# Selective state-space layer, then attention layer, both with routed experts

A Trainium2 kernel in raw Bass, and a series of changes to it. Each change is traced through the code, then its result is given.

The first layer runs a 16-state selective scan for each of four batches. ACT builds the decays in `dA`, the PE spreads B into PSUM banks 0 and 1 and C into banks 2 and 3, DVE multiplies and scans into `hs`, DVE and Pool share the product with C in `hc`, and the PE adds the states into banks 4 to 7. The buffers `dA`, `hs`, `hc` and `c_sb` have two copies each, picked by the parity of the step; the second layer projects queries and keys, scores attention and interleaves eight gated experts with it. Each engine runs its own program, and only counting semaphores such as `scanned`, `b_used`, `c_used`, `c_ready`, `hc_ready` and `summed` order them. Those counts run across all batches, and several start above zero so that the first steps pass.

## The inputs

The reference program's inputs, by name, type and shape:

~~~text
L0_attn_x: float32 [4, 1024, 128]
L0_attn_W_in: float32 [512, 128]
L0_attn_conv_w: float32 [256, 1, 4]
L0_attn_conv_b: float32 [256]
L0_attn_W_x: float32 [32, 256]
L0_attn_W_dt: float32 [256, 256]
L0_attn_b_dt: float32 [256]
L0_attn_A_log: float32 [16]
L0_attn_D_param: float32 [256]
L0_attn_W_out: float32 [128, 256]
L0_attn_ln_g: float32 [256]
L0_attn_ln_b: float32 [256]
L0_ffn_wg: float32 [128, 8]
L0_ffn_W: float32 [8, 128, 128]
L0_ffn_b: float32 [8, 128]
L1_attn_Wq: float32 [128, 128]
L1_attn_bq: float32 [128]
L1_attn_Wk: float32 [128, 128]
L1_attn_bk: float32 [128]
L1_attn_Wv: float32 [128, 128]
L1_attn_bv: float32 [128]
L1_attn_Wo: float32 [128, 128]
L1_attn_bo: float32 [128]
L1_ffn_gate_w: float32 [128, 8]
L1_ffn_w1: float32 [8, 128, 512]
L1_ffn_w2: float32 [8, 512, 128]
~~~

## The kernel

This version passes the check below. Parts that the changes do not touch are left out, as marked.

~~~python
from contextlib import ExitStack
import numpy as np
import concourse.bass as bass
from concourse import mybir
F32 = mybir.dt.float32
BF16 = mybir.dt.bfloat16
I32 = mybir.dt.int32
ALU = mybir.AluOpType
ACT = mybir.ActivationFunctionType
AX_X = mybir.AxisListType.X
P = 128
B, T, D = 4, 1024, 128
NBLK = T // P
HALF = T // 2
DI, NH2 = 256, 2
NS = 16
TAPS = 4
E = 8
CAP0 = B * T // E
K1 = 2 * T // E
H, HD = 16, 8
HG = 4
HID = 512
EPS = 1e-5
PARTS = 96
LOWEST = float(np.finfo(np.float32).min)
ONE_BITS = 29
def mixed_layers(nc, t, out):
    with ExitStack() as ctx:
        def sb(name, shape, dt=F32, stack=ctx):
            return stack.enter_context(nc.sbuf_tensor(name, shape, dt))
        def sem(name):
            return ctx.enter_context(nc.semaphore(name))
        ps = ctx.enter_context(nc.psum_tensor("ps", [P, 8, HALF], F32))
        def banks(b, n, parts=P):
            return ps[0:parts, b:b + n, :].rearrange("p b c -> p (b c)")
        def over(ap, axis, n):
            v = ap.unsqueeze(axis)
            shape = list(v.shape)
            shape[axis] = n
            return v.broadcast_to(shape)
# ... lines 42 to 152 left out
        parts_dram = nc.dram_tensor("parts_dram", (2, 3, P, T), BF16, kind="Internal").ap()
        top_dram = nc.dram_tensor("top_dram", (3, H * NBLK, P), BF16, kind="Internal").ap()
        sems = {}
        def S(name):
            if name not in sems:
                sems[name] = sem(name)
            return sems[name]
# ... lines 160 to 167 left out
        N_LOADS = 16 * len(loads)
# ... lines 169 to 171 left out
            (q_op[72:PARTS], t["q_tail"]), (k_op[72:PARTS], t["k_tail"]),
        ]
        N_LOADS1 = 16 * len(loads1)
        TOP_AHEAD = 4
        HALF_AHEAD = 2
        HID_AHEAD = 16
        DVE_PART = 3 * T // 4
        EXP_AHEAD = 5
        TILE = (0, 1, 2, 0, 1, 2, 0, 1)
        LAG = (2, 2, 5, 3, 3, 3, 3, 3)
        conv_b, b_dt, ln_g, ln_b, d_par = (chan[:, i, :] for i in range(5))
        def y_ps(c):
            return ps[:, 4:8, :].rearrange("p (h c) t -> p c h t", c=2)[:, c]
        def alone(engine):
            engine.sem_inc(S("passed"), 1)
        cols = [slice(c * HALF, (c + 1) * HALF) for c in range(2)]
        block = ctx.enter_context(nc.Block())
        @block.sync
        def _(sp):
            for b in range(B):
                sp.dma_start(x_all[:, b], t["x"][b].rearrange("(k p) d -> p k d", p=P)).then_inc(S("x_loaded"), 16)
            for dst, src in loads:
                sp.dma_start(dst, src).then_inc(S("w_loaded"), 16)
            sp.wait_ge(S("probs_ready"), 2)
            for dst, src in loads1:
                sp.dma_start(dst, src).then_inc(S("w1_loaded"), 16)
            def store_parts(b, i):
                sp.wait_ge(S("qk_parts_ready"), 2 * b + i + 1)
                sp.dma_start(parts_dram[i].rearrange("j p t -> p j t"), qk_parts[i]).then_inc(S(f"parts_stored{i}"), 16)
            sp.sem_inc(S(f"ops_loaded{H // 2}"), 1)
            def first_weights(b):
                for e in range(2):
                    sp.wait_ge(S("hid_used"), 8 * (b * E + e) - 8 + HID_AHEAD)
                    sp.dma_start(w1[e][:], t["w1"][e]).then_inc(S(f"expert_loaded{e}"), 16)
                    sp.dma_start(w2[e][:], t["w2"][e].rearrange("(m p) d -> p m d", p=P)).then_inc(S(f"expert_loaded{e}"), 16)
            def sequence(b, more):
                sp.wait_ge(S("pv_done"), b * 32 + 2)
                sp.dma_start(q_op[72:75], t["q_tail"][0:3]).then_inc(S("ops_loaded0"), 16)
                def load_ops(op, i, h0):
                    hh = slice(h0, h0 + H // 2)
                    for j in range(9):
# ... lines 213 to 239 left out
            sequence(B - 1, False)
            sp.wait_ge(S("stored"), 16 * B)
        @block.gpsimd
        def _(pool):
            pool.wait_ge(S("w_loaded"), N_LOADS)
            for k in range(TAPS):
                i = nc.gpsimd.tensor_tensor(w_tap[:, k, :], w_in[:, 0:DI], tap_b[:, k, :], ALU.mult)
            i.then_inc(S("taps_ready"), 1)
            pool.sem_inc(S("hc_ready"), 2)
            def times_c(i, n):
                pool.wait_ge(S("scanned"), n + 3)
                pool.wait_ge(S("c_ready"), n + 2)
                pool.wait_ge(S("summed"), n + 1)
                nc.gpsimd.tensor_tensor(hc[i][:, 0, DVE_PART:], hs[i][:, 0, DVE_PART:], c_sb[i][:, DVE_PART:], ALU.mult)
                nc.gpsimd.tensor_tensor(hc[i][:, 1], hs[i][:, 1], c_sb[i][:], ALU.mult).then_inc(S("hc_ready"), 1)
            with pool.Fori(0, B) as b:
                for n, h in enumerate((1, 0)):
                    pool.wait_ge(S("u1_ready"), 2 * b + n + 1)
                    nc.gpsimd.tensor_tensor(hc[0][:, h], hs[1][:, h], dA[0][:, h], ALU.subtract).then_inc(S("lost_ready"), 1)
                with pool.Fori(0, NS // 2) as s2:
                    for i in range(2):
                        times_c(i, b * NS + s2 * 2 + i)
            with pool.Fori(0, B) as b:
                pool.wait_ge(S("acc_zero"), b + 1)
                alone(pool)
                with pool.Fori(0, E) as e:
                    for c in range(2):
                        n = (b * E + e) * 2 + c
                        pool.wait_ge(S("weighted_ready"), n + 2)
                        pool.wait_ge(S("acc_done"), n + 2)
                        nc.gpsimd.tensor_tensor(acc[:, cols[c]], acc[:, cols[c]], weighted, ALU.add).then_inc(S("acc_done"), 1)
        @block.scalar
        def _(act):
            A = nc.scalar.activation
            act.wait_ge(S("w_loaded"), N_LOADS)
            A(a_exp[:], a_log[:], ACT.Exp).then_inc(S("a_exp_ready"), 1)
            act.sem_inc(S("c_ready"), 1)
            act.wait_ge(S("setup"), 1)
            def norms(n):
                act.wait_ge(S("var_ready"), n + 1)
                A(std[:], mv[:, :, 1], ACT.Sqrt, bias=eps_col[:]).then_inc(S("std_ready"), 1)
                for b in range(B):
                    act.wait_ge(S("xnT_ps"), n * B + b + 1)
                    A(xnT_all[:, b, TAPS - 1:], banks(2 * (b % 3), 2), ACT.Copy).then_inc(S("xnT_ready"), 1)
                act.wait_ge(S("lg_ready"), n + 1)
                A(ex[:], lg[:], ACT.Exp).then_inc(S("ex_ready"), 1)
            def decay(i, s, n):
                act.wait_ge(S("scanned"), n + 1)
                act.wait_ge(S("dt_seen"), 1)
                A(dA[i][:, :, 1:], dt_[:, :, 1:], ACT.Exp, scale=a_neg[:, bass.ds(s, 1)]).then_inc(S("decay_ready"), 1)
            def keep_c(i, n):
                act.wait_ge(S("c_ps"), n + 1)
                act.wait_ge(S("hc_ready"), n + 1)
                A(c_sb[i][:], banks(2, 2), ACT.Copy).then_inc(S("c_ready"), 1)
            def front(b):
                act.wait_ge(S("conv_ps"), 2 * b + 1)
                A(xc[:, 0, :], banks(0, 2), ACT.Silu, bias=conv_b[:, 0:1]).then_inc(S("xc_ready"), 1)
                act.wait_ge(S("gateT_ps"), b + 1)
                A(gateT[:], banks(6, 2, E), ACT.Copy)
                A(gparts[:], banks(6, 2, PARTS), ACT.Copy).then_inc(S("part1"), 1)
                act.wait_ge(S("conv_ps"), 2 * b + 2)
                A(xc[:, 1, :], banks(4, 2), ACT.Silu, bias=conv_b[:, 1:2]).then_inc(S("xc_ready"), 1)
                act.wait_ge(S("rest_ready"), 2 * b + 1)
                A(gparts[32:64, :], rest[32:64, :], ACT.Copy)
                A(mid[64:96, :], rest[64:96, :], ACT.Copy).then_inc(S("part2"), 1)
            def middle(b):
                for n, h in enumerate((1, 0)):
                    act.wait_ge(S("dt_ps"), 2 * b + 2)
                    if h == 0:
                        act.wait_ge(S("relu_ready"), 2 * b + 1)
                    A(dt_[:, h, :], banks(2 + 2 * h, 2), ACT.Abs, bias=b_dt[:, h:h + 1]).then_inc(S("abs_ready"), 1)
                for n, h in enumerate((1, 0)):
                    act.wait_ge(S("abs_ready"), 2 * b + n + 1)
                    A(dA[0][:, h], dt_[:, h], ACT.Exp, scale=-1.0).then_inc(S("u_ready"), 1)
                for n, h in enumerate((1, 0)):
                    act.wait_ge(S("u_ready"), 2 * b + n + 1)
                    A(dA[1][:, h], dA[0][:, h], ACT.Ln, bias=1.0).then_inc(S("ln_ready"), 1)
                act.wait_ge(S("bc_ps"), b + 1)
                A(bc[:], banks(0, 2, PARTS), ACT.Copy).then_inc(S("part1"), 1)
                for h in range(NH2):
                    i = A(skip[:, h, :], xc[:, h, :], ACT.Identity, scale=d_par[:, h:h + 1], bias=ln_b[:, h:h + 1])
                i.then_inc(S("skip_ready"), 1)
                act.wait_ge(S("rest_ready"), 2 * b + 2)
                A(bc[32:64, :], rest[32:64, :], ACT.Copy)
                A(mid[64:96, :], rest[64:96, :], ACT.Copy).then_inc(S("part2"), 1)
                act.wait_ge(S("dt_ready"), 2 * b + 2)
                for i in range(2):
                    decay(i, i, b * NS + i)
                act.wait_ge(S("ffn_done"), b * E + E + 2)
                A(s_gT[:], banks(6, 2), ACT.Silu).then_inc(S("s_g_ready"), 1)
                for i in range(2):
                    keep_c(i, b * NS + i)
                with act.Fori(1, NS // 2) as s2:
                    for i in range(2):
                        decay(i, s2 * 2 + i, b * NS + s2 * 2 + i)
                        keep_c(i, b * NS + s2 * 2 + i)
            def tail(b):
                act.wait_ge(S("summed"), b * NS + NS + 2)
                for c in range(2):
                    A(hs[0][:, :, cols[c]], y_ps(c), ACT.Copy).then_inc(S("y_ready"), 1)
                for c in range(2):
                    act.wait_ge(S("yc_ready"), 2 * b + c + 1)
                    A(dA[0][:, :, cols[c]], hs[1][:, :, cols[c]], ACT.Square).then_inc(S("sq_ready"), 1)
                for c in range(2):
                    act.wait_ge(S("yvar_ps"), 2 * b + c + 1)
                    A(c_sb[0][:, cols[c]], ps[:, 2 + c, :], ACT.Ln, bias=eps_col[:]).then_inc(S("lnvar"), 1)
                for c in range(2):
                    act.wait_ge(S("lnvar"), 2 * b + c + 1)
                    A(c_sb[1][:, cols[c]], c_sb[0][:, cols[c]], ACT.Exp, scale=-0.5).then_inc(S("yrstd_ready"), 1)
                for c in range(2):
                    act.wait_ge(S("z_ps"), 2 * b + c + 1)
                    A(zs[:, :, cols[c]], y_ps(c), ACT.Silu).then_inc(S("zs_ready"), 1)
            norms(0)
            front(0)
            with act.Fori(0, B - 1) as b:
                middle(b)
                tail(b)
                front(b + 1)
            middle(B - 1)
            tail(B - 1)
# ... lines 360 to 364 left out
            def first_gates(b):
                act.wait_ge(S("gpadT_ps"), b + 1)
                A(gparts1[:], banks(4, 2, PARTS), ACT.Copy).then_inc(S("gpart1"), 1)
            def second_gates(b):
                act.wait_ge(S("grest_ready"), b + 1)
                A(gparts1[32:64, :], grest[32:64, :], ACT.Copy)
                A(gmid[64:96, :], grest[64:96, :], ACT.Copy).then_inc(S("gpart2"), 1)
            def first_part(b, i):
                act.wait_ge(S("rot_ready"), 2 * b + i + 1)
                A(qk_parts[i][:, 0, :], rot[0], ACT.Copy).then_inc(S("qk_part1"), 1)
            def second_part(b, i):
                act.wait_ge(S("qk_rest"), 2 * b + i + 1)
                A(qk_parts[i][:, 1, :], rot[1], ACT.Copy).then_inc(S("qk_part2"), 1)
            def middle(b):
                def half_out(h, k):
# ... lines 380 to 382 left out
                    A(half_sb[k % 4], ps[:, 3 + k % 2, :], ACT.Copy).then_inc(S("s_half"), 1)
                def expert(n, between):
                    for c in range(2):
                        act.wait_ge(S("gate1_ps"), 2 * n + c + 1)
                        act.wait_ge(S("acc_done"), 2 * n + c + 1)
                        A(gate_sb[c], ps[:, 5 + c, :], ACT.Copy).then_inc(S("gate_sb_ready"), 1)
                        between(c, 0)
                        for q in range(4):
                            u = 8 * n + 4 * c + q
                            act.wait_ge(S("hid_ps"), u + 1)
                            act.wait_ge(S("hid_used"), u - 3 + HID_AHEAD)
                            A(hid[q], ps[:, 5 + (c + 1 + q) % 2, :], ACT.Gelu_apprx_tanh).then_inc(S("hid_ready"), 1)
                            between(c, q + 1)
                def qk_between(c, step):
                    if c == 0 and step == 2:
                        first_part(b, 1)
                    if c == 0 and step == 4:
                        second_part(b, 1)
                def nothing(c, step):
                    pass
                expert(b * E, qk_between)
                expert(b * E + 1, nothing)
                with act.Fori(1, E // 2 - 1) as e2:
                    for i in range(2):
                        def halves_between(c, step):
                            for u in ((), range(2), range(2, 6), range(6, 10), range(10, 16))[step]:
                                half_out(e2 * 8 - 8 + i * 4 + c * 2 + u // NBLK, u % NBLK)
# ... lines 410 to 438 left out
            def tail(b, more):
                if more:
                    first_gates(b + 1)
                A(acc_bf[:], acc[:], ACT.Copy).then_inc(S("acc_bf_ready"), 1)
                act.wait_ge(S("acc_bf_ready"), b + 1)
                A(silu_bf[:], acc_bf[:], ACT.Silu).then_inc(S("silu_ready"), 1)
                act.wait_ge(S("attT_ps"), b + 1)
                A(attT[:], banks(6, 2), ACT.Copy).then_inc(S("attT_ready"), 1)
                if more:
                    act.wait_ge(S("silu_ready"), b + 1)
                    second_gates(b + 1)
                    first_part(b + 1, 0)
                act.wait_ge(S("s1_ps"), b + 1)
                A(s1T[:], banks(4, 2), ACT.Identity, bias=b_qk[:, 4:5]).then_inc(S("s1_ready"), 1)
                if more:
                    second_part(b + 1, 0)
# ... lines 455 to 460 left out
                tail(b, True)
            middle(B - 1)
            tail(B - 1, False)
        @block.vector
        def _(dve):
            V = nc.vector
            V.memset(eps_col[:], EPS)
            V.memset(ones_bf[:], 1.0)
            V.memset(zeros_bf[:], 0.0)
            V.memset(mean_w[:], 1.0 / DI)
            V.memset(xnT_all[:, :, 0:TAPS - 1], 0.0)
            V.memset(gate0[:], 0.0)
            dve.wait_ge(S("a_exp_ready"), 1)
            V.tensor_scalar(a_neg[:], a_exp[:], -1.0, None, ALU.mult).then_inc(S("setup"), 1)
            dve.sem_inc(S("scanned"), 2)
            dve.sem_inc(S("b_used"), 1)
            dve.sem_inc(S("c_used"), 1)
            dve.sem_inc(S("parts_ready"), 1)
            dve.sem_inc(S("dt_seen"), 1)
            dve.sem_inc(S("x1_ready"), 1)
            dve.wait_ge(S("x_loaded"), 16 * B)
            def norms(n):
                tokens = x_all[:].rearrange("p b k d -> p (b k) d")
                for k in range(B * NBLK):
                    i = V.bn_stats(bn[:, k, :], tokens[:, k, :])
                i.then_inc(S("stats_ready"), 1)
                dve.wait_ge(S("stats_ready"), n + 1)
                for k in range(B * NBLK):
                    i = V.bn_aggr(mv[:, k, :], bn[:, k, :])
                i.then_inc(S("var_ready"), 1)
                dve.wait_ge(S("std_ready"), n + 1)
                V.reciprocal(rstd[:], std[:]).then_inc(S("rstd_ready"), 1)
                dve.wait_ge(S("rstd_ready"), n + 1)
                for b in range(B):
                    if n * B + b >= 2:
                        dve.wait_ge(S("xnT_ps"), n * B + b - 1)
                    for k in range(NBLK):
                        r = b * NBLK + k
                        i = V.tensor_scalar(xn[b % 2][:, k, :], x_all[:, b, k, :], mv[:, r, 0:1], rstd[:, r:r + 1],
                                            ALU.subtract, ALU.mult)
                    i.then_inc(S("xn_ready"), 1)
            def router(n, result):
# ... lines 503 to 505 left out
                dve.wait_ge(S("m8_ready"), n + 1)
                V.tensor_tensor(lg[:], logits, over(m8[:], 2, E), ALU.subtract).then_inc(S("lg_ready"), 1)
                dve.wait_ge(S("ex_ready"), n + 1)
                V.tensor_reduce(s8[:], ex[:], AX_X, ALU.add).then_inc(S("s8_ready"), 1)
                dve.wait_ge(S("s8_ready"), n + 1)
                V.reciprocal(r8[:], s8[:]).then_inc(S("r8_ready"), 1)
                dve.wait_ge(S("r8_ready"), n + 1)
                V.tensor_tensor(result, ex[:], over(r8[:], 2, E), ALU.mult).then_inc(S("probs_ready"), 1)
                dve.wait_ge(S("probs_ready"), n + 1)
            def second_parts(parts, bank, n):
                dve.wait_ge(S("part1"), n + 1)
                dve.wait_ge(S("parts_ready"), n + 1)
                V.tensor_tensor(rest[:], banks(bank, 2, PARTS), parts[:], ALU.subtract).then_inc(S("rest_ready"), 1)
            def third_parts(parts, n):
                dve.wait_ge(S("rest_ready"), n + 1)
                dve.wait_ge(S("part2"), n + 1)
                V.tensor_tensor(parts[64:96, :], rest[64:96, :], mid[64:96, :], ALU.subtract).then_inc(S("parts_ready"), 1)
            def times_c(i, n):
                dve.wait_ge(S("c_ready"), n + 2)
                dve.wait_ge(S("summed"), n + 1)
                dve.wait_ge(S("scanned"), n + 3)
                V.tensor_tensor(hc[i][:, 0, 0:DVE_PART], hs[i][:, 0, 0:DVE_PART], banks(2, 2)[:, 0:DVE_PART],
                                ALU.mult).then_inc(S("c_used"), 1)
            def scan_step(i, n, first=False):
                dve.wait_ge(S("b_ps"), n + 1)
                dve.wait_ge(S("hc_ready"), n + 1)
                dve.wait_ge(S("c_used"), n)
                V.tensor_tensor(hs[i][:], xc[:], over(banks(0, 2), 1, NH2), ALU.mult).then_inc(S("b_used"), 1)
                if not first:
                    times_c(1 - i, n - 1)
                dve.wait_ge(S("b_used"), n + 2)
                dve.wait_ge(S("decay_ready"), n + 1)
                h = hs[i][:].rearrange("p h t -> p (h t)")
                V.tensor_tensor_scan(h, dA[i][:].rearrange("p h t -> p (h t)"), h, 0.0,
                                     ALU.mult, ALU.add).then_inc(S("scanned"), 1)
            norms(0)
            dve.wait_ge(S("w_loaded"), N_LOADS)
            router(0, probs0[:])
            V.tensor_reduce(pmax[:], probs0[:], AX_X, ALU.max).then_inc(S("pmax_ready"), 1)
            dve.wait_ge(S("pmax_ready"), 1)
            V.tensor_tensor(eqw[:], probs0[:], over(pmax[:], 2, E), ALU.is_equal).then_inc(S("eq_ready"), 1)
            dve.wait_ge(S("eq_ready"), 1)
            V.tensor_tensor(eqw[:], eqw[:], over(rank_w[:], 1, B * NBLK), ALU.mult).then_inc(S("eqw_ready"), 1)
            dve.wait_ge(S("eqw_ready"), 1)
            V.tensor_reduce(first[:], eqw[:], AX_X, ALU.max).then_inc(S("first_ready"), 1)
            dve.wait_ge(S("first_ready"), 1)
            V.tensor_tensor(choice_bf[:], eqw[:], over(first[:], 2, E), ALU.is_equal).then_inc(S("choice_ready"), 1)
            V.tensor_tensor(choice[:], eqw[:], over(first[:], 2, E), ALU.is_equal).then_inc(S("choice_f32_ready"), 1)
            dve.wait_ge(S("pos_ps"), 1)
            dve.wait_ge(S("choice_f32_ready"), 1)
# ... lines 556 to 560 left out
            def front(b):
                for g in range(3):
                    i = V.tensor_scalar(gate0[:, :, 32 * g:32 * g + E], gates0[:, b], 1.0, None, ALU.mult)
                i.then_inc(S("gate0_ready"), 1)
            def middle(b):
# ... lines 566 to 586 left out
                for n, h in enumerate((1, 0)):
                    dve.wait_ge(S("lost_ready"), 2 * b + n + 1)
                    dve.wait_ge(S("relu_ln_ready"), 2 * b + n + 1)
                    V.tensor_tensor(dt_[:, h], hs[0][:, h], hc[0][:, h], ALU.subtract).then_inc(S("dt_ready"), 1)
                    expert_in(3 + n)
                for i in range(2):
# ... lines 593 to 598 left out
                expert_in(6, 7)
                scan_step(0, b * NS, first=True)
                scan_step(1, b * NS + 1)
                with dve.Fori(1, NS // 2) as s2:
                    for i in range(2):
                        scan_step(i, b * NS + s2 * 2 + i)
                times_c(1, b * NS + NS - 1)
            def tail(b, more):
                if more:
                    front(b + 1)
                for c in range(2):
                    dve.wait_ge(S("ymean_ps"), 2 * b + c + 1)
                    V.tensor_tensor(hs[1][:, :, cols[c]], hs[0][:, :, cols[c]], over(ps[:, c, :], 1, NH2),
                                    ALU.subtract).then_inc(S("yc_ready"), 1)
                for c in range(2):
                    dve.wait_ge(S("yc_ready"), 2 * b + c + 1)
                    dve.wait_ge(S("yrstd_ready"), 2 * b + c + 1)
                    V.tensor_tensor(hc[0][:, :, cols[c]], hs[1][:, :, cols[c]], over(c_sb[1][:, cols[c]], 1, NH2),
                                    ALU.mult).then_inc(S("yn_ready"), 1)
                for c in range(2):
                    dve.wait_ge(S("yn_ready"), 2 * b + c + 1)
                    for h in range(NH2):
                        i = V.scalar_tensor_tensor(hc[1][:, h, cols[c]], hc[0][:, h, cols[c]], ln_g[:, h:h + 1],
                                                   skip[:, h, cols[c]], ALU.mult, ALU.add)
                    i.then_inc(S("yd_ready"), 1)
                for c in range(2):
                    dve.wait_ge(S("yd_ready"), 2 * b + c + 1)
                    dve.wait_ge(S("zs_ready"), 2 * b + c + 1)
                    V.tensor_tensor(hc[0][:, :, cols[c]], hc[1][:, :, cols[c]], zs[:, :, cols[c]], ALU.mult).then_inc(S("mix_ready"), 1)
                if more:
                    second_parts(gparts, 6, 2 * b + 2)
                for c in range(2):
                    dve.wait_ge(S("s0_ps"), 2 * b + c + 1)
                    V.tensor_tensor(c_sb[0][:, cols[c]], s_gT[:, cols[c]], ps[:, 2 + c, :], ALU.mult).then_inc(S("sg_ready"), 1)
                for c in range(2):
                    dve.wait_ge(S("sgT_ps"), 2 * b + c + 1)
                    x_half = x_all[:, b, c * NBLK // 2:(c + 1) * NBLK // 2].rearrange("p k d -> p (k d)")
                    V.tensor_tensor(x_half, x_half, ps[:, c, :], ALU.add).then_inc(S("x1_ready"), 1)
                if more:
                    third_parts(gparts, 2 * b + 2)
# ... lines 639 to 691 left out
            def front(b):
                V.tensor_scalar(xT[:], xnT_all[:, b, TAPS - 1:], 1.0, None, ALU.mult).then_inc(S("xT_ready"), 1)
                for i in range(3):
                    j = V.tensor_scalar(gpad[:, :, 32 * i:32 * i + E], gate1[:, b], 1.0, None, ALU.mult)
                j.then_inc(S("gpad_ready"), 1)
# ... lines 697 to 703 left out
            def rotary(b, i):
# ... lines 705 to 708 left out
                V.scalar_tensor_tensor(rot[1], banks(2, 2), b_qk[:, 2 * i + 1:2 * i + 2], sin[:],
                                       ALU.add, ALU.mult).then_inc(S("halves_ready"), 1)
            def rotary_sum(b, i):
                dve.wait_ge(S("halves_ready"), 2 * b + i + 1)
                V.tensor_tensor(rot[0], rot[0], rot[1], ALU.add).then_inc(S("rot_ready"), 1)
            def remainder(b, i):
# ... lines 715 to 717 left out
            def third_part(b, i):
                dve.wait_ge(S("qk_rest"), 2 * b + i + 1)
                dve.wait_ge(S("qk_part2"), 2 * b + i + 1)
                V.tensor_tensor(qk_parts[i][:, 2, :], rot[1], qk_parts[i][:, 1, :], ALU.subtract).then_inc(S("qk_parts_ready"), 1)
            def middle(b):
                V.memset(acc[:], 0.0).then_inc(S("acc_zero"), 1)
                def head_tops(h):
                    odd, h0 = h
                    for k in range(NBLK):
                        n = (b * H + h0 + odd) * NBLK + k
                        dve.wait_ge(S("s_near_ps"), n + 1)
                        dve.wait_ge(S("s_half"), n + 1 + HALF_AHEAD)
                        if k % 2 == 0:
                            dve.wait_ge(S("top_out"), (b * H + h0 + odd) * (NBLK // 2) + k // 2 + 1)
                        V.tensor_tensor_scan(top_run[k // 2 % 2][:, k % 2, :], half_sb[k % 4], ps[:, (odd * NBLK + k) % 3, :],
                                             LOWEST, ALU.max, ALU.max).then_inc(S("top_done"), 1)
                        if k % 2:
                            dve.wait_ge(S("top_done"), n + 1 + TOP_AHEAD)
                            V.tensor_scalar(top[:, bass.ds((h0 + odd) * NBLK + k - 1, 2)], top_run[k // 2 % 2][:, :, HALF - 1],
                                            1.0, None, ALU.mult).then_inc(S("top_out"), 1)
                def weigh(n, c):
                    dve.wait_ge(S("gate_sb_ready"), 2 * n + c + 2)
# ... lines 740 to 751 left out
                for c in range(2):
                    weigh(b * E + 1, c)
                with dve.Fori(1, E // 2 - 1) as e2:
                    for i in range(2):
                        for c in range(2):
                            for h in range(2):
                                head_tops((i * 4 + c * 2 + h, e2 * 8 - 8))
                            weigh(b * E + e2 * 2 + i, c)
                dve.wait_ge(S("top_part1"), b + 1)
                V.tensor_tensor(top_rest[:], ps[:, 0, 0:P], top_parts[:, 0, :], ALU.subtract).then_inc(S("top_rest_ready"), 1)
                dve.wait_ge(S("top_rest_ready"), b + 1)
                dve.wait_ge(S("top_part2"), b + 1)
                V.tensor_tensor(top_parts[:, 2, :], top_rest[:], top_parts[:, 1, :], ALU.subtract).then_inc(S("top_parts_ready"), 1)
# ... lines 765 to 768 left out
                def group_v(g):
                    dve.wait_ge(S("pv_done"), (b * 4 + g) * 8 + 2)
                    V.tensor_scalar(v_grp[:, :, :, 0:HD],
                                    v_tok[:, :, bass.ds(g * HG * HD, HG * HD)].rearrange("p k (j d) -> p k j d", j=HG),
                                    1.0, None, ALU.mult).then_inc(S("v_grp_ready"), 1)
                def divide(g):
                    ng = b * 4 + g
# ... lines 776 to 786 left out
            def tail(b, more, divide):
                if more:
                    front(b + 1)
                divide(3)
                if more:
                    rest_gates(b + 1)
                    rotary(b + 1, 0)
                    third_gates(b + 1)
                    rotary_sum(b + 1, 0)
                dve.wait_ge(S("silu_ready"), b + 1)
                dve.wait_ge(S("s1_ready"), b + 1)
                V.tensor_tensor(o_T[:], s1T[:], silu_bf[:], ALU.mult).then_inc(S("sg1_ready"), 1)
                if more:
                    remainder(b + 1, 0)
                dve.wait_ge(S("sg1_ps"), b + 1)
                xb = x_all[:, b].rearrange("p k d -> p (k d)")
                V.tensor_tensor(xb, xb, banks(6, 2), ALU.add).then_inc(S("out_ready"), 1)
                if more:
                    third_part(b + 1, 0)
# ... lines 806 to 816 left out
        def _(pe):
            M = nc.tensor.matmul
# ... lines 819 to 826 left out
            def norms(n, wg):
                def logits(b):
                    pe.wait_ge(S("xnT_ready"), n * B + b + 1)
                    for k in range(NBLK):
                        r = b * NBLK + k
                        i = M(ps[:, 6, r * E:(r + 1) * E], xnT_all[:, b, TAPS - 1 + k * P:TAPS - 1 + (k + 1) * P], wg[:],
                              start=True, stop=True)
                    return i
                for b in range(B):
                    pe.wait_ge(S("xn_ready"), n * B + b + 1)
                    if b == 3:
                        pe.wait_ge(S("xnT_ready"), n * B + 1)
                    turn(lambda k: xn[b % 2][:, k, :], 2 * (b % 3)).then_inc(S("xnT_ps"), 1)
                    if b:
                        logits(b - 1)
                logits(B - 1).then_inc(S("lg_ps"), 1)
            def spread(s, bank, done):
                for c in range(2):
                    i = M(ps[:, bank + c, :], pick[:, s, :], bc[:, cols[c]], start=True, stop=True)
                i.then_inc(S(done), 1)
            def spread_b(s, n):
                pe.wait_ge(S("b_used"), n + 1)
                spread(s, 0, "b_ps")
            def spread_c(s, n):
                pe.wait_ge(S("c_ready"), n + 1)
                pe.wait_ge(S("c_used"), n + 1)
                spread(s + NS, 2, "c_ps")
            def sum_states(i, n):
                pe.wait_ge(S("hc_ready"), n + 3)
                pe.wait_ge(S("c_used"), n + 2)
                for h in range(NH2):
                    for c in range(2):
                        m = M(ps[:, 4 + 2 * h + c, :], ident[:], hc[i][:, h, cols[c]], start=False, stop=False,
                              skip_group_check=True)
                m.then_inc(S("summed"), 1)
            def conv(b, h, c):
                for k in range(TAPS):
# ... lines 864 to 878 left out
            def middle(b):
# ... lines 880 to 918 left out
                        pe.wait_ge(S("s_g_ready"), b + 1)
                        for k in range(4):
                            M(ps[:, 4 + k, :], zeros_bf[:, 0:P], zeros_bf[:], start=True, stop=False, skip_group_check=True)
                with pe.Fori(1, NS // 2 - 1) as s2:
                    for i in range(2):
                        s = s2 * 2 + i
                        spread_b(s + 1, n0 + s + 1)
                        spread_c(s, n0 + s)
                        sum_states(i, n0 + s - 2)
                for s in (NS - 2, NS - 1):
                    if s < NS - 1:
                        spread_b(s + 1, n0 + s + 1)
                    spread_c(s, n0 + s)
                    sum_states(s % 2, n0 + s - 2)
                sum_states(0, n0 + NS - 2)
                sum_states(1, n0 + NS - 1)
            def over_channels(b, src, bank, ready, done):
                for c in range(2):
                    pe.wait_ge(S(ready), 2 * b + c + 1)
                    for k in range(NH2):
                        i = M(ps[:, bank + c, :], mean_w[:], src[:, k, cols[c]], start=(k == 0), stop=(k == NH2 - 1))
                    i.then_inc(S(done), 1)
            def tail(b, more):
                over_channels(b, hs[0], 0, "y_ready", "ymean_ps")
                z_path(b)
                over_channels(b, dA[0], 2, "sq_ready", "yvar_ps")
                if more:
                    pe.wait_ge(S("yc_ready"), 2 * b + 2)
                    conv(b + 1, 0, 0)
                    conv(b + 1, 0, 1)
                    pe.wait_ge(S("zs_ready"), 2 * b + 2)
                    gates(b + 1)
                    conv(b + 1, 1, 0)
                for c in range(2):
                    pe.wait_ge(S("mix_ready"), 2 * b + c + 1)
                    for k in range(NH2):
                        i = M(ps[:, 2 + c, :], w_out[:, k, :], hc[0][:, k, cols[c]], start=(k == 0), stop=(k == NH2 - 1))
                    i.then_inc(S("s0_ps"), 1)
                if more:
                    conv(b + 1, 1, 1)
                    pe.wait_ge(S("xc_ready"), 2 * b + 3)
                for c in range(2):
                    pe.wait_ge(S("sg_ready"), 2 * b + c + 1)
                    for k in range(NBLK // 2):
                        kk = c * NBLK // 2 + k
                        i = nc.tensor.transpose(ps[:, c, k * P:(k + 1) * P], c_sb[0][:, kk * P:(kk + 1) * P], ident[:])
                    i.then_inc(S("sgT_ps"), 1)
# ... lines 966 to 1005 left out
            pe.sem_inc(S("hid_used"), HID_AHEAD)
            def project(b, i, j):
                for c in range(2):
                    m = M(ps[:, 2 * j + c, :], w_qk[:, 2 * i + j, :], xT[:, cols[c]], start=True, stop=True)
                if j == 1:
                    m.then_inc(S("qk_ps"), 1)
            def front_gates(b):
                pe.wait_ge(S("gpad_ready"), b + 1)
                for k in range(NBLK):
                    m = nc.tensor.transpose(ps[0:PARTS, 4 + k // 4, (k % 4) * P:(k % 4 + 1) * P], gpad[:, k, :], ident[:])
                m.then_inc(S("gpadT_ps"), 1)
            def front_k(b):
                pe.wait_ge(S("halves_ready"), 2 * b + 1)
                for j in range(2):
                    project(b, 1, j)
            def front_q(b):
                pe.wait_ge(S("xT_ready"), b + 1)
                for j in range(2):
                    project(b, 0, j)
            def middle(b):
                def score(h, v):
# ... lines 1027 to 1029 left out
                    for c, bank, done in ((1, 3 + v % 2, "s_far_ps"), (0, v % 3, "s_near_ps")):
# ... lines 1031 to 1034 left out
                        M(ps[:, bank, :], q_op[:, h + v // NBLK, k * P:(k + 1) * P], k_op[:, h + v // NBLK, cols[c]],
                          start=True, stop=True).then_inc(S(done), 1)
                def expert(e, i, between):
                    n = b * E + e
                    pe.wait_ge(S(f"expert_loaded{i}"), b * 128 + (e - i) * 16 + 32)
                    for c in range(2):
                        pe.wait_ge(S("hid_ready"), 8 * n + 4 * c + 1)
                        M(ps[:, 5 + c, :], pick[:, e, :], gparts1[:, cols[c]], start=True, stop=True).then_inc(S("gate1_ps"), 1)
                        def up(q):
                            if q == 1:
                                pe.wait_ge(S("gate_sb_ready"), 2 * n + c + 2)
                            else:
                                pe.wait_ge(S("hid_ready"), 8 * n + 4 * c + max(q, 1) + 1)
                            M(ps[:, 5 + (c + 1 + q) % 2, :], w1[i][:, q * P:(q + 1) * P], xT[:, cols[c]],
                              start=True, stop=True).then_inc(S("hid_ps"), 1)
                        def down(q):
                            pe.wait_ge(S("hid_ready"), 8 * n + 4 * c + q + 3)
                            if q == 0:
                                pe.wait_ge(S("weighted_ready"), 2 * n + c + 1)
                            M(ps[:, 7, :], w2[i][:, q, :], hid[q], start=(q == 0), stop=(q == 3)).then_inc(S("hid_used"), 1)
                        for step, (product, q) in enumerate(((up, 0), (up, 1), (down, 0), (up, 2), (down, 1), (up, 3),
                                                             (down, 2), (down, 3))):
                            product(q)
                            between(c, step)
                def values_between(c, step):
                    if c == 1 and step == 0:
                        pe.wait_ge(S("halves_ready"), 2 * b + 2)
                        for k in range(NBLK):
                            m = M(ps[:, k // 4, (k % 4) * P:(k % 4 + 1) * P], xT[:, k * P:(k + 1) * P], w_v[:],
                                  start=True, stop=True)
                        m.then_inc(S("v_ps"), 1)
                def nothing(c, step):
                    pass
                pe.wait_ge(S("gparts1_ready"), b + 1)
                pe.wait_ge(S("out_ready"), b + 1)
                expert(0, 0, values_between)
                expert(1, 1, nothing)
                pe.wait_ge(S("ops_loaded0"), 16 * 19 * (b + 1))
                pe.wait_ge(S("v_ready"), b + 1)
                alone(pe)
                with pe.Fori(1, E // 2 - 1) as e2:
                    pe.wait_ge(S(f"ops_loaded{H // 2}"), 16 * 18 * (b + e2 - 1) + 1)
                    for i in range(2):
                        def scores_between(c, step):
                            for u in range(2):
                                score(e2 * 8 - 8, i * 32 + c * 16 + step * 2 + u)
                        expert(e2 * 2 + i, i, scores_between)
                pe.wait_ge(S("top_out"), (b + 1) * P // 2 + 2)
                nc.tensor.transpose(ps[:, 0, 0:P], top[:], ident[:]).then_inc(S("top_ps"), 1)
                for i in range(2):
                    expert(E - 2 + i, i, nothing)
# ... lines 1086 to 1125 left out
            def tail(b, more, turn_o):
                if more:
                    front_gates(b + 1)
                turn_o(H // HG - 1)
                if more:
                    front_q(b + 1)
                turn(lambda k: att[:, k, :], 6).then_inc(S("attT_ps"), 1)
                pe.wait_ge(S("attT_ready"), b + 1)
                if more:
                    pe.wait_ge(S("grest_ready"), b + 2)
                for c in range(2):
                    m = M(ps[:, 4 + c, :], w_o[:], attT[:, cols[c]], start=True, stop=True)
                m.then_inc(S("s1_ps"), 1)
                if more:
                    front_k(b + 1)
                pe.wait_ge(S("sg1_ready"), b + 1)
                turn(lambda k: o_T[:, k * P:(k + 1) * P], 6).then_inc(S("sg1_ps"), 1)
            front_gates(0)
            front_q(0)
            front_k(0)
            with pe.Fori(0, B - 1) as b:
                tail(b, True, middle(b))
            tail(B - 1, False, middle(B - 1))
def rotary_tables():
    inv = (np.float32(1.0) / np.float32(10000.0) ** (np.arange(0, HD, 2, dtype=np.float32) / np.float32(HD)))
    angle = np.arange(T, dtype=np.float32)[None, :] * inv[:, None].astype(np.float32)
    angle = np.tile(np.concatenate([angle, angle]), (H, 1)).astype(np.float32)
    sign = np.where(np.arange(P) % 2 == 0, -1.0, 1.0).astype(np.float32)[:, None]
    return {"cos": np.cos(angle), "sin": sign * np.sin(angle)}
def host_constants():
# ... lines 1156 to 1161 left out
    return {
# ... lines 1163 to 1168 left out
        "rank_w": np.tile(np.arange(E, 0, -1, dtype=np.float32), (P, 1)),
    }
def kernel(**inputs):
# ... lines 1172 to 1174 left out
    def halves(w):
        return w.reshape(2, P, -1).transpose(1, 0, 2)
# ... lines 1177 to 1205 left out
    aps = {k[3:]: nc.dram_tensor(k, v.shape, mybir.dt.from_np(v.dtype), kind="ExternalInput").ap()
           for k, v in arrays.items()}
    out = nc.dram_tensor("out", (B, T, D), F32, kind="ExternalOutput").ap()
# ... lines 1209 to 1212 left out
~~~

## The check

Each version is built for the chip and then run in the instruction-level simulator with its race detector on. The run must end, and the outputs must be finite and agree with the reference within bounds. A version can fail by a data race (a PSUM bank conflict among them), a semaphore race, a deadlock, NaN or inf, wrong values, a read of memory that it has not written, or a refusal by the build. The simulator fills memory that was never written with NaN and refuses most reads of bytes that still belong to an earlier tile.

## Change 1, to the kernel above

~~~diff
--- before.py
+++ after.py
@@ -175,7 +175,7 @@
         TOP_AHEAD = 4
         HALF_AHEAD = 2
         HID_AHEAD = 16
-        DVE_PART = 3 * T // 4
+        DVE_PART = 5 * T // 8
         EXP_AHEAD = 5
         TILE = (0, 1, 2, 0, 1, 2, 0, 1)
         LAG = (2, 2, 5, 3, 3, 3, 3, 3)
@@ -290,6 +290,7 @@
             def keep_c(i, n):
                 act.wait_ge(S("c_ps"), n + 1)
                 act.wait_ge(S("hc_ready"), n + 1)
+                act.wait_ge(S("c_used"), n + 1)
                 A(c_sb[i][:], banks(2, 2), ACT.Copy).then_inc(S("c_ready"), 1)
             def front(b):
                 act.wait_ge(S("conv_ps"), 2 * b + 1)
@@ -474,7 +475,7 @@
             V.tensor_scalar(a_neg[:], a_exp[:], -1.0, None, ALU.mult).then_inc(S("setup"), 1)
             dve.sem_inc(S("scanned"), 2)
             dve.sem_inc(S("b_used"), 1)
-            dve.sem_inc(S("c_used"), 1)
+            dve.sem_inc(S("c_used"), 2)
             dve.sem_inc(S("parts_ready"), 1)
             dve.sem_inc(S("dt_seen"), 1)
             dve.sem_inc(S("x1_ready"), 1)
@@ -524,12 +525,12 @@
                 dve.wait_ge(S("c_ready"), n + 2)
                 dve.wait_ge(S("summed"), n + 1)
                 dve.wait_ge(S("scanned"), n + 3)
-                V.tensor_tensor(hc[i][:, 0, 0:DVE_PART], hs[i][:, 0, 0:DVE_PART], banks(2, 2)[:, 0:DVE_PART],
+                V.tensor_tensor(hc[i][:, 0, 0:DVE_PART], hs[i][:, 0, 0:DVE_PART], c_sb[i][:, 0:DVE_PART],
                                 ALU.mult).then_inc(S("c_used"), 1)
             def scan_step(i, n, first=False):
                 dve.wait_ge(S("b_ps"), n + 1)
                 dve.wait_ge(S("hc_ready"), n + 1)
-                dve.wait_ge(S("c_used"), n)
+                dve.wait_ge(S("c_used"), n + 1)
                 V.tensor_tensor(hs[i][:], xc[:], over(banks(0, 2), 1, NH2), ALU.mult).then_inc(S("b_used"), 1)
                 if not first:
                     times_c(1 - i, n - 1)
@@ -849,11 +850,10 @@
                 spread(s, 0, "b_ps")
             def spread_c(s, n):
                 pe.wait_ge(S("c_ready"), n + 1)
-                pe.wait_ge(S("c_used"), n + 1)
                 spread(s + NS, 2, "c_ps")
             def sum_states(i, n):
                 pe.wait_ge(S("hc_ready"), n + 3)
-                pe.wait_ge(S("c_used"), n + 2)
+                pe.wait_ge(S("c_used"), n + 3)
                 for h in range(NH2):
                     for c in range(2):
                         m = M(ps[:, 4 + 2 * h + c, :], ident[:], hc[i][:, h, cols[c]], start=False, stop=False,
@@ -922,8 +922,8 @@
                 with pe.Fori(1, NS // 2 - 1) as s2:
                     for i in range(2):
                         s = s2 * 2 + i
+                        spread_c(s, n0 + s)
                         spread_b(s + 1, n0 + s + 1)
-                        spread_c(s, n0 + s)
                         sum_states(i, n0 + s - 2)
                 for s in (NS - 2, NS - 1):
                     if s < NS - 1:
~~~

The change makes DVE's `times_c` read `c_sb[i]` instead of PSUM, sets `DVE_PART` to `5 * T // 8`, shifts the `c_used` counts, and issues `spread_c` before `spread_b` in the PE loop. Two things are to be checked: whether each `c_used` threshold names the step whose use of `c_sb[i]`, `hs[i]` or `hc[i]` must be finished, and whether the reordered PE loop leaves every wait reachable.

`c_used` starts at 2 and each DVE product adds 1, so step `n` brings it to `n + 3`. `keep_c(i, n)` overwrites `c_sb[i]`, last used by step `n - 2`; it waits for `c_used` and `hc_ready` at `n + 1`, the counts of DVE's and Pool's products of that step. `scan_step` overwrites `hs[i]` under the same two counts. `sum_states` reads `hc[i]` at `n + 3` on both, step `n` itself, so the batch's last `summed` also puts ACT's tail behind the products' reads of `hs` and `c_sb`. DVE no longer reads banks 2 and 3 in the step loop, so `spread_c` needs only ACT's copy, which `c_ready` counts.

In a PE trip, `spread_c` of step `s` needs `keep_c` of `s - 1`, hence the C spread of `s - 1` and the products of `s - 3`. `spread_b` of `s + 1` needs the `hs` write of `s`, hence the B spread of `s` and the products of `s - 2`. The sum of `s - 2` needs those same products, which rest on the C spread of `s - 2` and the sum of `s - 4`. All of that PE work is issued earlier, so every wait is reachable.

Verdict: it passes the check.

Result: the version passed the check.

## Change 2, on top of change 1

~~~diff
--- before.py
+++ after.py
@@ -256,9 +256,12 @@
                 for n, h in enumerate((1, 0)):
                     pool.wait_ge(S("u1_ready"), 2 * b + n + 1)
                     nc.gpsimd.tensor_tensor(hc[0][:, h], hs[1][:, h], dA[0][:, h], ALU.subtract).then_inc(S("lost_ready"), 1)
-                with pool.Fori(0, NS // 2) as s2:
+                with pool.Fori(0, NS // 2 - 1) as s2:
                     for i in range(2):
                         times_c(i, b * NS + s2 * 2 + i)
+                times_c(0, b * NS + NS - 2)
+                pool.wait_ge(S("c_used"), b * NS + NS + 2)
+                pool.sem_inc(S("hc_ready"), 1)
             with pool.Fori(0, B) as b:
                 pool.wait_ge(S("acc_zero"), b + 1)
                 alone(pool)
@@ -335,8 +338,11 @@
                         decay(i, s2 * 2 + i, b * NS + s2 * 2 + i)
                         keep_c(i, b * NS + s2 * 2 + i)
             def tail(b):
-                act.wait_ge(S("summed"), b * NS + NS + 2)
-                for c in range(2):
+                for c in range(2):
+                    if c == 0:
+                        act.wait_ge(S("y_half"), b + 1)
+                    else:
+                        act.wait_ge(S("summed"), b * NS + NS + 2)
                     A(hs[0][:, :, cols[c]], y_ps(c), ACT.Copy).then_inc(S("y_ready"), 1)
                 for c in range(2):
                     act.wait_ge(S("yc_ready"), 2 * b + c + 1)
@@ -603,7 +609,13 @@
                 with dve.Fori(1, NS // 2) as s2:
                     for i in range(2):
                         scan_step(i, b * NS + s2 * 2 + i)
-                times_c(1, b * NS + NS - 1)
+                n = b * NS + NS - 1
+                dve.wait_ge(S("c_ready"), n + 2)
+                dve.wait_ge(S("summed"), n + 1)
+                dve.wait_ge(S("scanned"), n + 3)
+                for c, done in ((0, "last_hc"), (1, "c_used")):
+                    V.tensor_tensor(hc[1][:, :, cols[c]], hs[1][:, :, cols[c]], over(c_sb[1][:, cols[c]], 1, NH2),
+                                    ALU.mult).then_inc(S(done), 1)
             def tail(b, more):
                 if more:
                     front(b + 1)
@@ -931,7 +943,15 @@
                     spread_c(s, n0 + s)
                     sum_states(s % 2, n0 + s - 2)
                 sum_states(0, n0 + NS - 2)
-                sum_states(1, n0 + NS - 1)
+                for c in range(2):
+                    if c == 0:
+                        pe.wait_ge(S("last_hc"), b + 1)
+                    else:
+                        pe.wait_ge(S("c_used"), n0 + NS + 2)
+                    for h in range(NH2):
+                        m = M(ps[:, 4 + 2 * h + c, :], ident[:], hc[1][:, h, cols[c]], start=False, stop=False,
+                              skip_group_check=True)
+                    m.then_inc(S(("y_half", "summed")[c]), 1)
             def over_channels(b, src, bank, ready, done):
                 for c in range(2):
                     pe.wait_ge(S(ready), 2 * b + c + 1)
~~~

The change gives the whole last product to DVE in two column halves, has Pool raise `hc_ready` itself for that step, and lets ACT start on the first half at `y_half`. Two things are to be checked: whether `hc_ready` reaches the count for step `NS - 2` only after Pool's product is in `hc[0]`, and whether `y_half` implies that ACT may read `y_ps(0)` and overwrite `hs[0]`.

`hc_ready` starts at 2, the shortened Pool loop adds 14, and the product of step 14 lifts it from 16 to 17 when `hc[0]` is written. Pool then waits for `c_used` at 18 and issues `pool.sem_inc(S("hc_ready"), 1)`. DVE reaches 18 with the second half of its last product, which waited for `c_ready` 17, `summed` 16 and `scanned` 18; none of these follows Pool's product of step 14. The increment runs on the sequencer, which by the Trainium skill (PSUM — Partial Sum Buffer) waits for earlier instructions to be dispatched, not completed. It can turn 16 into 17 while the product is in flight. The PE's `sum_states(0, n0 + NS - 2)` waits for 17 and then reads an unfinished `hc[0]`.

`y_half` follows the matmuls into banks 4 and 6, which are `y_ps(0)`, while the PE goes on to banks 5 and 7. For Pool's read of `hs[0]` it rests on the same wait for 17, so ACT's overwrite of `hs[0]` inherits the race.

Verdict: it fails with a semaphore race.

Result: the version failed with a semaphore race.

~~~text
SemaphoreRace: Pool (I-388) increments semaphore 119:hc_ready from 17 to 18 and is not ordered after PE (I-5718)'s wait for it >= 17, which can be met by Pool (I-384) (incremented it to 17) and also by this update: on hardware the wait may pass after either.
~~~

## Change 3, on top of change 1

~~~diff
--- before.py
+++ after.py
@@ -189,7 +189,7 @@
         @block.sync
         def _(sp):
             for b in range(B):
-                sp.dma_start(x_all[:, b], t["x"][b].rearrange("(k p) d -> p k d", p=P)).then_inc(S("x_loaded"), 16)
+                sp.dma_start(x_all[:, b], t["x"][b].rearrange("(k p) d -> p k d", p=P)).then_inc(S(f"x_loaded{b}"), 16)
             for dst, src in loads:
                 sp.dma_start(dst, src).then_inc(S("w_loaded"), 16)
             sp.wait_ge(S("probs_ready"), 2)
@@ -351,6 +351,7 @@
                     act.wait_ge(S("z_ps"), 2 * b + c + 1)
                     A(zs[:, :, cols[c]], y_ps(c), ACT.Silu).then_inc(S("zs_ready"), 1)
             norms(0)
+            act.wait_ge(S("a_neg_ready"), 1)
             front(0)
             with act.Fori(0, B - 1) as b:
                 middle(b)
@@ -465,24 +466,23 @@
         @block.vector
         def _(dve):
             V = nc.vector
-            V.memset(eps_col[:], EPS)
             V.memset(ones_bf[:], 1.0)
             V.memset(zeros_bf[:], 0.0)
             V.memset(mean_w[:], 1.0 / DI)
             V.memset(xnT_all[:, :, 0:TAPS - 1], 0.0)
             V.memset(gate0[:], 0.0)
-            dve.wait_ge(S("a_exp_ready"), 1)
-            V.tensor_scalar(a_neg[:], a_exp[:], -1.0, None, ALU.mult).then_inc(S("setup"), 1)
+            V.memset(eps_col[:], EPS).then_inc(S("setup"), 1)
             dve.sem_inc(S("scanned"), 2)
             dve.sem_inc(S("b_used"), 1)
             dve.sem_inc(S("c_used"), 2)
             dve.sem_inc(S("parts_ready"), 1)
             dve.sem_inc(S("dt_seen"), 1)
             dve.sem_inc(S("x1_ready"), 1)
-            dve.wait_ge(S("x_loaded"), 16 * B)
             def norms(n):
                 tokens = x_all[:].rearrange("p b k d -> p (b k) d")
                 for k in range(B * NBLK):
+                    if n == 0 and k % NBLK == 0:
+                        dve.wait_ge(S(f"x_loaded{k // NBLK}"), 16)
                     i = V.bn_stats(bn[:, k, :], tokens[:, k, :])
                 i.then_inc(S("stats_ready"), 1)
                 dve.wait_ge(S("stats_ready"), n + 1)
@@ -541,6 +541,8 @@
                                      ALU.mult, ALU.add).then_inc(S("scanned"), 1)
             norms(0)
             dve.wait_ge(S("w_loaded"), N_LOADS)
+            dve.wait_ge(S("a_exp_ready"), 1)
+            V.tensor_scalar(a_neg[:], a_exp[:], -1.0, None, ALU.mult).then_inc(S("a_neg_ready"), 1)
             router(0, probs0[:])
             V.tensor_reduce(pmax[:], probs0[:], AX_X, ALU.max).then_inc(S("pmax_ready"), 1)
             dve.wait_ge(S("pmax_ready"), 1)
@@ -722,8 +724,7 @@
                 V.tensor_tensor(qk_parts[i][:, 2, :], rot[1], qk_parts[i][:, 1, :], ALU.subtract).then_inc(S("qk_parts_ready"), 1)
             def middle(b):
                 V.memset(acc[:], 0.0).then_inc(S("acc_zero"), 1)
-                def head_tops(h):
-                    odd, h0 = h
+                def head_tops(h0, odd):
                     for k in range(NBLK):
                         n = (b * H + h0 + odd) * NBLK + k
                         dve.wait_ge(S("s_near_ps"), n + 1)
@@ -756,7 +757,7 @@
                     for i in range(2):
                         for c in range(2):
                             for h in range(2):
-                                head_tops((i * 4 + c * 2 + h, e2 * 8 - 8))
+                                head_tops(e2 * 8 - 8, i * 4 + c * 2 + h)
                             weigh(b * E + e2 * 2 + i, c)
                 dve.wait_ge(S("top_part1"), b + 1)
                 V.tensor_tensor(top_rest[:], ps[:, 0, 0:P], top_parts[:, 0, :], ALU.subtract).then_inc(S("top_rest_ready"), 1)
~~~

The change splits `x_loaded` into one semaphore per batch, raises `setup` at the `eps_col` memset, computes `a_neg` after `norms(0)` under `a_neg_ready`, and gives `head_tops` two arguments. Two things are to be checked: whether `setup` and `a_neg_ready` order every reader of `eps_col` and `a_neg` behind its write without a circular wait, and whether every `x_all` read follows the load of its batch.

The DVE prologue now ends its memsets with `V.memset(eps_col[:], EPS).then_inc(S("setup"), 1)` and has no wait before it. ACT raises `a_exp_ready`, waits for `setup`, and only then reads `eps_col` in `norms(0)` and later in `tail`. DVE writes `a_neg` after its own `norms(0)`, under `w_loaded` and `a_exp_ready`, and then goes on to `router(0, probs0[:])`, whose `lg_ready` ACT's `norms(0)` needs. Nothing that the `a_neg` line waits for lies behind ACT's `a_neg_ready` wait. That wait stands before `front(0)`, and `decay`, which reads `a_neg`, is called from `middle`.

Each load adds 16 to its own `x_loaded{b}`. `tokens` flattens `b` and `k`, so index `k` lies in batch `k // 8`, and the waits at `k` of 0, 8, 16 and 24 name batches 0 to 3 just before the first read of each. The normalising reads of `x_all[:, b, k, :]` come after `stats_ready`, behind all four waits. In `head_tops` the definition and the call change together, so `h0` and `odd` keep their values.

Verdict: it passes the check.

Result: the version passed the check.

## Change 4, to the kernel above

~~~diff
--- before.py
+++ after.py
@@ -175,7 +175,7 @@
         TOP_AHEAD = 4
         HALF_AHEAD = 2
         HID_AHEAD = 16
-        DVE_PART = 3 * T // 4
+        DVE_PART = 5 * T // 8
         EXP_AHEAD = 5
         TILE = (0, 1, 2, 0, 1, 2, 0, 1)
         LAG = (2, 2, 5, 3, 3, 3, 3, 3)
@@ -256,9 +256,13 @@
                 for n, h in enumerate((1, 0)):
                     pool.wait_ge(S("u1_ready"), 2 * b + n + 1)
                     nc.gpsimd.tensor_tensor(hc[0][:, h], hs[1][:, h], dA[0][:, h], ALU.subtract).then_inc(S("lost_ready"), 1)
-                with pool.Fori(0, NS // 2) as s2:
+                with pool.Fori(0, NS // 2 - 1) as s2:
                     for i in range(2):
                         times_c(i, b * NS + s2 * 2 + i)
+                times_c(0, b * NS + NS - 2)
+                pool.wait_ge(S("c_used"), b * NS + NS + 2)
+                pool.wait_ge(S("hc_ready"), b * NS + NS + 1)
+                pool.sem_inc(S("hc_ready"), 1)
             with pool.Fori(0, B) as b:
                 pool.wait_ge(S("acc_zero"), b + 1)
                 alone(pool)
@@ -602,7 +606,13 @@
                 with dve.Fori(1, NS // 2) as s2:
                     for i in range(2):
                         scan_step(i, b * NS + s2 * 2 + i)
-                times_c(1, b * NS + NS - 1)
+                n = b * NS + NS - 1
+                dve.wait_ge(S("c_ready"), n + 2)
+                dve.wait_ge(S("summed"), n + 1)
+                dve.wait_ge(S("scanned"), n + 3)
+                for c, done in ((0, "last_hc"), (1, "c_used")):
+                    V.tensor_tensor(hc[1][:, :, cols[c]], hs[1][:, :, cols[c]], over(c_sb[1][:, cols[c]], 1, NH2),
+                                    ALU.mult).then_inc(S(done), 1)
             def tail(b, more):
                 if more:
                     front(b + 1)
@@ -849,11 +859,10 @@
                 spread(s, 0, "b_ps")
             def spread_c(s, n):
                 pe.wait_ge(S("c_ready"), n + 1)
-                pe.wait_ge(S("c_used"), n + 1)
                 spread(s + NS, 2, "c_ps")
             def sum_states(i, n):
                 pe.wait_ge(S("hc_ready"), n + 3)
-                pe.wait_ge(S("c_used"), n + 2)
+                pe.wait_ge(S("c_used"), n + 3)
                 for h in range(NH2):
                     for c in range(2):
                         m = M(ps[:, 4 + 2 * h + c, :], ident[:], hc[i][:, h, cols[c]], start=False, stop=False,
~~~

The change sets `DVE_PART` to `5 * T // 8`, gives the last product to DVE in two halves, has Pool raise `hc_ready` for it, drops `spread_c`'s `c_used` wait and raises `sum_states`'s threshold. Two things are to be checked: whether `c_used` reaches the counts that Pool and `sum_states` await at a batch's end, and whether `spread_c` overwrites banks 2 and 3 only after DVE's `times_c` has read them.

`c_used` still starts at 1; in the first batch DVE adds 15 for steps 0 to 14 and 1 for the second half of the last product, which makes 17. Pool waits for `b * NS + NS + 2`, 18, and so does `sum_states(1, n0 + NS - 1)` with `n + 3`. DVE's next increments lie behind its tail, whose `ymean_ps` needs ACT's tail and so the `summed` count of that very sum. The batch cannot close; this is a second fault, reached only after step 15.

DVE's `times_c` still reads `banks(2, 2)[:, 0:DVE_PART]`: all of bank 2 and 128 columns of bank 3. `spread_c(s, n)` now waits only for `c_ready >= n + 1`, raised by `keep_c` of step `n - 1`. That same count releases DVE's product of step `n - 1`. `b_used` vouches only for an `hs` write that DVE issues before that product. With `n = 1` the PE may write bank 2 for step 1 while DVE reads it for step 0, a conflict met fourteen steps ahead of the stall.

Verdict: it fails with a data race.

Result: the version failed with a data race.

~~~text
PsumBankConflict: PSUM bank conflict (core 0): PE WRITE(ps) and the earlier DVE READ(ps) both use PSUM bank 2, partitions 0-31, and nothing orders them: the earlier instruction is DVE instruction #147 and engine PE is only synchronized with DVE instructions through #146. Two engines may not access one 2048-byte PSUM bank within the same 32-partition quadrant at the same time, reads included and whether or not their bytes overlap (here partitions 0-127 on DVE and 0-127 on PE): the bank is one single-ported RAM per partition and the hardware does not arbitrate. On trn2 the NEFF runs to completion and NRT reports TRAINIUM_NC_ERROR_TYPE_PSUM_COLLISION (NRT_EXEC_COMPLETED_WITH_ERR, code 1004), a colliding read can return corrupted data and a colliding Activation or DVE write is mostly dropped; measured for every pairing of a PE write, an Activation read or write and a DVE read or write in one block, clean across quadrants and across banks. Order the two with a semaphore wait, or put them on different banks. (neuron-cc's scheduler fences such pairs, in a pass concourse does not run; Tile serializes the accesses to each PSUM bank.)
[cut]
~~~

## Change 5, on top of change 1

~~~diff
--- before.py
+++ after.py
@@ -256,9 +256,13 @@
                 for n, h in enumerate((1, 0)):
                     pool.wait_ge(S("u1_ready"), 2 * b + n + 1)
                     nc.gpsimd.tensor_tensor(hc[0][:, h], hs[1][:, h], dA[0][:, h], ALU.subtract).then_inc(S("lost_ready"), 1)
-                with pool.Fori(0, NS // 2) as s2:
+                with pool.Fori(0, NS // 2 - 1) as s2:
                     for i in range(2):
                         times_c(i, b * NS + s2 * 2 + i)
+                times_c(0, b * NS + NS - 2)
+                pool.wait_ge(S("c_used"), b * NS + NS + 2)
+                pool.wait_ge(S("hc_ready"), b * NS + NS + 1)
+                pool.sem_inc(S("hc_ready"), 1)
             with pool.Fori(0, B) as b:
                 pool.wait_ge(S("acc_zero"), b + 1)
                 alone(pool)
@@ -603,7 +607,13 @@
                 with dve.Fori(1, NS // 2) as s2:
                     for i in range(2):
                         scan_step(i, b * NS + s2 * 2 + i)
-                times_c(1, b * NS + NS - 1)
+                n = b * NS + NS - 1
+                dve.wait_ge(S("c_ready"), n + 2)
+                dve.wait_ge(S("summed"), n + 1)
+                dve.wait_ge(S("scanned"), n + 3)
+                for c, done in ((0, "last_hc"), (1, "c_used")):
+                    V.tensor_tensor(hc[1][:, :, cols[c]], hs[1][:, :, cols[c]], over(c_sb[1][:, cols[c]], 1, NH2),
+                                    ALU.mult).then_inc(S(done), 1)
             def tail(b, more):
                 if more:
                     front(b + 1)
@@ -931,7 +941,15 @@
                     spread_c(s, n0 + s)
                     sum_states(s % 2, n0 + s - 2)
                 sum_states(0, n0 + NS - 2)
-                sum_states(1, n0 + NS - 1)
+                for c in range(2):
+                    if c == 0:
+                        pe.wait_ge(S("last_hc"), b + 1)
+                    else:
+                        pe.wait_ge(S("c_used"), n0 + NS + 2)
+                    for h in range(NH2):
+                        m = M(ps[:, 4 + 2 * h + c, :], ident[:], hc[1][:, h, cols[c]], start=False, stop=False,
+                              skip_group_check=True)
+                m.then_inc(S("summed"), 1)
             def over_channels(b, src, bank, ready, done):
                 for c in range(2):
                     pe.wait_ge(S(ready), 2 * b + c + 1)
~~~

The change gives the last step's product to DVE in two column halves, sums each half on the PE under `last_hc` and `c_used`, and has Pool raise `hc_ready` for that step after two waits. Two things are to be checked: whether Pool's `hc_ready` increment comes only after its own step `NS - 2` product has landed, and whether each half of `hc[1]` is complete before the PE sums it.

`hc_ready` starts at 2; the loop's 14 products and `times_c(0, b * NS + NS - 2)` bring it to 17 in the first batch. Pool's second wait asks for that 17. An update attached to an engine instruction fires on its completion, as the Trainium skill (PSUM — Partial Sum Buffer) states, so the bare increment to 18 follows the landed product of step 14. The first wait asks `c_used` for 18: a start of 2, 15 products and the second half of the last one. DVE's last product itself asks for `c_ready` 17, `summed` 16 and `scanned` 18, none of which needs Pool to pass these waits. At 18, `hc_ready` thus also says that step 15 has finished with `hs[1]` and `c_sb[1]`.

DVE writes `hc[1][:, :, cols[0]]` with `last_hc` and the other half with `c_used`. The PE sums `cols[0]` at `last_hc >= b + 1` and `cols[1]` at `c_used >= n0 + NS + 2`, so each matmul reads a counted half. `summed` rises once after both, which keeps 16 per batch.

Verdict: it passes the check.

Result: the version passed the check.

## Change 6, on top of change 5

~~~diff
--- before.py
+++ after.py
@@ -863,7 +863,7 @@
                 spread(s + NS, 2, "c_ps")
             def sum_states(i, n):
                 pe.wait_ge(S("hc_ready"), n + 3)
-                pe.wait_ge(S("c_used"), n + 3)
+                pe.wait_ge(S("c_used"), n + 2)
                 for h in range(NH2):
                     for c in range(2):
                         m = M(ps[:, 4 + 2 * h + c, :], ident[:], hc[i][:, h, cols[c]], start=False, stop=False,
~~~

The change lowers the `c_used` threshold in `sum_states` from `n + 3` to `n + 2`, while the split sums of the last step keep their own waits. Two things are to be checked: whether `sum_states` inside the PE's `Fori` loop is ordered behind DVE's write of its part of `hc[i]`, and whether the `sum_states` calls for steps `NS - 3` and `NS - 2`, after the last `spread_b`, are too.

`sum_states(i, n)` now asks `c_used` for `n + 2`. The count starts at 2 and DVE's product of step `n` makes it `n + 3`, so the wait names step `n - 1`. In the `Fori` body the sum of step `s - 2` comes after `spread_b(s + 1, n0 + s + 1)`, whose `b_used` count DVE raises with the `hs` write of step `s`. `scan_step` releases that write only at `c_used` `s + 1`, the count of step `s - 2`, so every sum in the loop reads a finished `hc[i]`.

The last `spread_b`, for step 15, runs in the pass `s = 14` and vouches for step 12. The pass `s = 15` sums step 13 after `spread_c` alone. That spread needs `keep_c` of step 14, which asks `c_used` for 15 in the first batch; the sum asks 15 too, step 12's count. `hc_ready` 16 stands for Pool's part. DVE writes columns 0 to 639 of `hc[1]` after the `hs` write of step 14, and the PE may read them during that write. The sum of step 14, asking 16, has the same gap later.

Verdict: it fails with a data race.

Result: the version failed with a data race.

~~~text
RaceCondition: Single-core race (core 0)
READ(hc1) without proper synchronization with prior op WRITE(hc1) which is DVE instruction #186, but this READ is only synchronized with DVE instructions through #185.
Prior Instruction I-2919 : DVE TensorTensor wait:S[scanned]>=R[DVE_tmp_2916] out=[dt.float32@hc1_set:[[2048, 128], [1, 640]]] in=[dt.float32@hs1_set:[[2048, 128], [1, 640]], dt.float32@c_sb1_set:[[1024, 128], [1, 640]]] op=AluOpType.mult  update:S[c_used]++1
Current Instruction I-5712 :  PE Matmult wait:S[c_used]>=R[PE_tmp_5694] out=[dt.float32@ps_set+2048:[[4096, 128], [1, 512]]] in=[dt.float32@hc1_set:[[2048, 128], [1, 512]], dt.float32@ident_set:[[128, 128], [1, 128]]] start_tensor_calc=False stop_tensor_calc=False tile_size=(128, 128) tile_position=(0, 0) 
~~~

## Change 7, on top of change 3

~~~diff
--- before.py
+++ after.py
@@ -854,7 +854,7 @@
                 spread(s + NS, 2, "c_ps")
             def sum_states(i, n):
                 pe.wait_ge(S("hc_ready"), n + 3)
-                pe.wait_ge(S("c_used"), n + 3)
+                pe.wait_ge(S("c_used"), n + 2)
                 for h in range(NH2):
                     for c in range(2):
                         m = M(ps[:, 4 + 2 * h + c, :], ident[:], hc[i][:, h, cols[c]], start=False, stop=False,
@@ -923,8 +923,8 @@
                 with pe.Fori(1, NS // 2 - 1) as s2:
                     for i in range(2):
                         s = s2 * 2 + i
+                        spread_b(s + 1, n0 + s + 1)
                         spread_c(s, n0 + s)
-                        spread_b(s + 1, n0 + s + 1)
                         sum_states(i, n0 + s - 2)
                 for s in (NS - 2, NS - 1):
                     if s < NS - 1:
~~~

The change lowers the `c_used` threshold in `sum_states` from `n + 3` to `n + 2` and puts `spread_b` back before `spread_c` in the PE's `Fori` loop. Two things are to be checked: whether every `sum_states` call, including those after the last `spread_b`, follows DVE's write of its part of `hc[i]`, and whether the loop's order leaves the waits on `b_used` and `c_ready` reachable.

DVE's product of step `n` brings `c_used` to `n + 3`, because the count starts at 2; `sum_states` at `n + 2` therefore waits for step `n - 1`. While `spread_b` runs ahead this is covered: its `b_used` wait for step `s + 1` follows the `hs` write of `s`, and `scan_step` held that write until `c_used` `s + 1`, step `s - 2`. The pass `s = 15` has no `spread_b`. Its sum of step 13 asks `c_used` for 15 in the first batch, and its `spread_c` rests on `keep_c` of step 14, which asks 15 as well: step 12. `hc_ready` 16 counts Pool's share. DVE issues the product of step 13 behind the `hs` write of 14, so the PE's matmul on `hc[1][:, 0, cols[0]]` can overlap DVE's write of columns 0 to 639.

The loop's order blocks nothing. `spread_b` of `s + 1` needs the `hs` write of `s`, which needs the products of `s - 2` and so the C spread of `s - 2`, issued two passes before. `spread_c` of `s` needs `keep_c` of `s - 1`, whose spread is one pass back. The run reaches the unordered read of `hc[1]`.

Verdict: it fails with a data race.

Result: the version failed with a data race.

~~~text
RaceCondition: Single-core race (core 0)
READ(hc1) without proper synchronization with prior op WRITE(hc1) which is DVE instruction #186, but this READ is only synchronized with DVE instructions through #185.
Prior Instruction I-2905 : DVE TensorTensor wait:S[scanned]>=R[DVE_tmp_2902] out=[dt.float32@hc1_set:[[2048, 128], [1, 640]]] in=[dt.float32@hs1_set:[[2048, 128], [1, 640]], dt.float32@c_sb1_set:[[1024, 128], [1, 640]]] op=AluOpType.mult  update:S[c_used]++1
Current Instruction I-5696 :  PE Matmult wait:S[c_used]>=R[PE_tmp_5678] out=[dt.float32@ps_set+2048:[[4096, 128], [1, 512]]] in=[dt.float32@hc1_set:[[2048, 128], [1, 512]], dt.float32@ident_set:[[128, 128], [1, 128]]] start_tensor_calc=False stop_tensor_calc=False tile_size=(128, 128) tile_position=(0, 0) 
~~~
